# A change to a kernel

A Trainium2 kernel in raw Bass. Each change is traced through the code before it is run; then its result is given, and at the end why.

## The inputs

From the reference program:

~~~python
kernel_name = 'mk_macaron_d1_jaxref_r8_037da5'
~~~

The reference program's inputs, by name, type and shape:

~~~text
L0_attn_hidden_states: float32 [16, 256, 128]
L0_attn_W_qkv: float32 [128, 512]
L0_attn_W_g: float32 [128, 256]
L0_attn_W_proj: float32 [256, 128]
L0_attn_decay: float32 [8]
L0_ffn_Wq: float32 [128, 128]
L0_ffn_bq: float32 [128]
L0_ffn_Wk: float32 [128, 128]
L0_ffn_bk: float32 [128]
L0_ffn_Wv: float32 [128, 128]
L0_ffn_bv: float32 [128]
L0_ffn_Wo: float32 [128, 128]
L0_ffn_bo: float32 [128]
L0_ffn_router_w: float32 [128, 1]
L0_ffn_router_b: float32 [1]
L0_ffn_W1: float32 [4, 128, 512]
L0_ffn_b1: float32 [4, 512]
L0_ffn_W2: float32 [4, 512, 128]
L0_ffn_b2: float32 [4, 128]
L0_ffn_ln1_g: float32 [128]
L0_ffn_ln1_b: float32 [128]
L0_ffn_ln2_g: float32 [128]
L0_ffn_ln2_b: float32 [128]
~~~

## The kernel

This version passes the check below. Parts that the changes do not touch are left out, as marked.

~~~python
import numpy as np
import concourse.bass as bass
from concourse import mybir
from contextlib import ExitStack
FP32 = mybir.dt.float32
FP32R = mybir.dt.float32r
INT32 = mybir.dt.int32
BF16 = mybir.dt.bfloat16
ALU = mybir.AluOpType
ACT = mybir.ActivationFunctionType
AX = mybir.AxisListType
P = 128
BATCH, SEQ, DM = 16, 256, 128
TT = SEQ // P
LN_EPS = 1e-5
NH, HD = 16, 8
GROUPS, GH = 4, 4
NE, DFF = 4, 512
CHUNKS = NE * DFF // P
CPE = DFF // P
SCALE = HD ** -0.5
RH, RK, RV, RGROUPS = 8, 16, 32, 4
QK_DIM, V_DIM, SCALE_BASE, GN_EPS = 128, 256, 512.0, 1e-5
MAGIC = 0x5F3759DF
TILE = 256
TILES = BATCH + NE - 1
SEEN = 11
# ... lines 28 to 34 stand in the diff
RING = 8
ROW = 2 * DM + 1
XT_RING = 9
VC = 32
PAIR = GH * VC + VC // 2
def ffn_selectors():
    sel = np.zeros((P, GROUPS, 4, P), np.float32)
    for g in range(GROUPS):
        for j in range(GH):
            for d in range(HD):
                p = (g * GH + j) * HD + d
                for kind, parts in enumerate(((0, 1), (2,), (0, 2), (1,))):
                    for part in parts:
                        sel[p, g, kind, 32 * j + HD * part + d] = 1.0
# ... lines 49 to 60 left out
def rotary_tables():
    f = np.float32
    half = QK_DIM // 2
# ... lines 64 to 66 left out
    inv_freq = f(1.0) / f(10000.0) ** (np.arange(half, dtype=f) / f(half))
    angle = pos[:, None] * inv_freq[None, :]
    sin, cos = np.sin(angle), np.cos(angle)
    sign = np.tile(np.array([-1.0, 1.0], f), half)[:, None]
# ... lines 71 to 74 left out
def constants():
# ... lines 76 to 84 left out
    tile_rows = np.tile(np.arange(TILES, dtype=np.float32) * TILE, (P, 1))
# ... lines 86 to 92 left out
def packed(A):
    A = dict(A)
    columns = A.pop("W_qkv").T
    A["W_qkv"] = np.concatenate([spread_heads(columns[0:QK_DIM]), spread_heads(columns[QK_DIM:2 * QK_DIM]), columns[2 * QK_DIM:]], 0).T
    A["Wo"] = pair_heads(A["Wo"])
    A["w_att"] = np.concatenate([A.pop(n) for n in ("Wq", "Wk", "Wv", "Wo")], 1)
    A["bias_rows"] = np.concatenate([A.pop("b1").reshape(CHUNKS, P), A.pop("bq")[None], A.pop("bk")[None], pair_heads(A["bv"])[None]], 0)
    A["vecs"] = np.concatenate([A.pop(n).reshape(-1) for n in ("bv", "bo", "ln1_g", "ln1_b", "ln2_g", "ln2_b", "router_w", "router_b")])
    return A
def wait(eng, sem, value):
    if isinstance(value, int) and value <= 0:
        return
    eng.wait_ge(sem, value)
def build(nc, A):
    ctx = ExitStack()
    with ctx:
        def sb(name, shape, dt=FP32):
            return ctx.enter_context(nc.sbuf_tensor(name, shape, dt))
        def sem(name):
            return ctx.enter_context(nc.semaphore(name))
        xs = sb("xs", [P, BATCH, TT, DM])
        rows = sb("rows", [P, BATCH, TT, ROW])
        x1_all, resid, row_token = rows[:, :, :, 0:DM], rows[:, :, :, DM:2 * DM], rows[:, :, :, 2 * DM:ROW]
        stage = rows[:].rearrange("p b t c -> p (b t c)")[:, 0:2048]
# ... lines 117 to 119 left out
        n_tok = n_row + TILES + NE
# ... lines 121 to 124 left out
        tile_rows, round_up = small[0:1, n_row:n_row + TILES], small[0:1, n_row + TILES:n_row + TILES + NE]
# ... lines 126 to 128 left out
        sel_att = small[:, P + 1:n_att]
        eidx = small[:, n_att:n_tri].rearrange("p (t e) -> p t e", t=TT)
        ident_r = sb("ident_r", [P, P], FP32R)
# ... lines 132 to 142 stand in the diff
        bv_b, bo_b, g1_b, b1_b, g2_b, b2_b, rw_b = (vecs[:, n * P:(n + 1) * P] for n in range(7))
        rb_b = vecs[:, 7 * P:7 * P + 1]
        eps_col = sb("eps_col", [P, 1])
# ... lines 146 to 149 left out
        s_nat = sb("s_nat", [P, TT, DM])
        sT = sb("sT", [P, SEQ])
        qk = sb("qk", [P, 2, SEQ])
# ... lines 153 to 167 left out
        token_bufs = sb("token_bufs", [P, 9, TT, DM])
        y1, n1, xt1, rprod = (token_bufs[:, n] for n in range(4))
        bv_rep = token_bufs[:, 8, 0, :]
        probs_flat = probs[:].rearrange("p r t q -> p (r t q)")
        xs_flat = xs[:].rearrange("p b t d -> p (b t d)")
# ... lines 173 to 179 stand in the diff
        pos_f = sb("pos_f", [P, TT, NE])
        pos_all = sb("pos_all", [P, BATCH, TT], INT32)
        tick = sb("tick", [1, 128])
        tl_i = sb("tl_i", [1, 2, NE], INT32)
        tl_f = sb("tl_f", [1, 2, NE])
        tl_g = sb("tl_g", [1, 3, TILES])
        tl_r = sb("tl_r", [1, 2, TILES])
        tile_at = sb("tile_at", [1, 2, TILES], INT32)
        te_i = sb("te_i", [1, 2, NE], INT32)
        te_f = sb("te_f", [1, 2, NE])
        te_g = sb("te_g", [1, 3, EARLY])
        te_r = sb("te_r", [1, 2, EARLY])
# ... lines 192 to 194 left out
        later_rows = sb("later_rows", [1, TILES])
# ... lines 196 to 214 left out
        wproj = sb("wproj", [P, 2, DM])
# ... lines 216 to 239 left out
        xt = [m.rearrange("p (t c) -> p t c", t=TT) for m in
# ... lines 241 to 248 left out
        x_mid = nc.dram_tensor("x_mid", (BATCH * SEQ, DM), FP32, kind="Internal").ap()
        w_pack = nc.dram_tensor("w_pack", (NE, P, PACK), FP32, kind="Internal").ap()
        decay_rows = nc.dram_tensor("decay_rows", (RH, P, 513), FP32, kind="Internal").ap()
        duo = [ctx.enter_context(nc.psum_tensor(f"duo{n}", [P, 1024], FP32)) for n in range(4)]
        bank = [duo[n // 2][:, (n % 2) * 512:(n % 2) * 512 + 512] for n in range(8)]
        score_duo, prob_duo = duo[0], duo[1]
        score_bank, prob_bank = bank[0:2], bank[2:4]
        pv_bank, bank_a, bank_b, bank_c = bank[4], bank[5], bank[6], bank[7]
        ld_x, ld_xs, ld_xr, ld_b, ld_a, ld_c = sem("ld_x"), sem("ld_xs"), sem("ld_xr"), sem("ld_b"), sem("ld_a"), sem("ld_c")
        wr_ready, rhi_ready, rlo_ps = sem("wr_ready"), sem("rhi_ready"), sem("rlo_ps")
        ld_w, ld_e, ld_r, ld_d, sel_ready = sem("ld_w"), sem("ld_e"), sem("ld_r"), sem("ld_d"), sem("sel_ready")
        set_dve, set_pe, set_act, set_pool, set_prow, set_scr = sem("set_dve"), sem("set_pe"), sem("set_act"), sem("set_pool"), sem("set_prow"), sem("set_scr")
        prep_ln, ln1, ln2 = sem("prep_ln"), sem("ln1"), sem("ln2")
        seed = {"ln2": sem("seed_ln2")}
        neg_mean = {"prep": sem("neg_mean_prep"), "ln1": sem("neg_mean_ln1")}
        ln_sem = {"prep": prep_ln, "ln1": ln1, "ln2": ln2}
        sT_ps, sT_ready = sem("sT_ps"), sem("sT_ready")
        qk_ps, hi_ready, lo_ready = sem("qk_ps"), sem("hi_ready"), sem("lo_ready")
        v_ps, v_ready, va_ready, vb_ready = sem("v_ps"), sem("v_ready"), sem("va_ready"), sem("vb_ready")
        resid_ready, last_scaled = sem("resid_ready"), sem("last_scaled")
        ex_ps, ex_ready = sem("ex_ps"), sem("ex_ready")
        score_ps, max_done, m_ps, q2_ready = sem("score_ps"), sem("max_done"), sem("m_ps"), sem("q2_ready")
        prob_ps, exp_done, pv_done = sem("prob_ps"), sem("exp_done"), sem("pv_done")
        un_ready, att_ps, att_ready = sem("un_ready"), sem("att_ps"), sem("att_ready")
        attT_ps, attT_ready, wo_ps, y1_ready = sem("attT_ps"), sem("attT_ready"), sem("wo_ps"), sem("y1_ready")
        x1_ready, router, pos_ps, pos_ready, sorted_out = sem("x1_ready"), sem("router"), sem("pos_ps"), sem("pos_ready"), sem("sorted_out")
# ... lines 275 to 283 stand in the diff
        rqk_ps, rot_ready, rqk_ready, heads_ready = sem("rqk_ps"), sem("rot_ready"), sem("rqk_ready"), sem("heads_ready")
        rv_ps, rv_ready, z_ps, th_ready, gz_ready = sem("rv_ps"), sem("rv_ready"), sem("z_ps"), sem("th_ready"), sem("gz_ready")
        rs_ps, ret_ready, ro_ps = sem("rs_ps"), sem("ret_ready"), sem("ro_ps")
        oT_ready, on_ps, sq_ready, on_ready = sem("oT_ready"), sem("on_ps"), sem("sq_ready"), sem("on_ready")
        yr_ready, yT_ps, yT_ready, pr_ps, xr_done = sem("yr_ready"), sem("yT_ps"), sem("yT_ready"), sem("pr_ps"), sem("xr_done")
# ... lines 289 to 307 left out
        def slots(first, last):
            return range(first, last + 1)
        def at(b, base):
            return bass.ds(b - base, 1)
# ... lines 312 to 315 left out
        def is_last(b, base):
            return isinstance(b, int) and b == base + BATCH - 1
        def drained(i, base):
# ... lines 319 to 324 stand in the diff
            return pv_bank if k < EARLY else bank[4 + k % 2]
        def heads_bank(b):
            return bank[5] if final(b) else bank[6]
        def tokens_bank(b):
            return bank[4] if final(b) else bank[6]
        def output_bank(b):
            return (bank[7] if b == BATCH - 3 else bank[2]) if late(b) else bank[4]
        @block.sync
        def _(sp):
            xv = A["x"].rearrange("b (t p) d -> p b t d", p=P)
            sp.dma_start(xs[:, 0:2], xv[:, 0:2]).then_inc(ld_x, 16)
            sp.dma_start(bias_rows, A["bias_rows"]).then_inc(ld_b, 16)
            sp.dma_start(small[:], A["c_small"]).then_inc(ld_b, 16)
            sp.dma_start(w_att[:].rearrange("p n d -> p (n d)"), A["w_att"]).then_inc(ld_a, 16)
# ... lines 339 to 344 stand in the diff
            sp.dma_start(sinT[:].rearrange("p a t -> p (a t)"), A["c_sin"]).then_inc(ld_r, 16)
            sp.dma_start(wqkv[:], A["W_qkv"]).then_inc(ld_r, 16)
            sp.dma_start(wg[:], A["W_g"]).then_inc(ld_r, 16)
            sp.dma_start(wproj[:], A["W_proj"].rearrange("(a p) d -> p a d", p=P)).then_inc(ld_r, 16)
            sp.dma_start(dec[:, 0:1], A["decay"].rearrange("(h a) -> h a", a=1)).then_inc(ld_r, 16)
            sp.wait_ge(set_zero, 2)
            def clear_rows(n):
# ... lines 352 to 371 stand in the diff
            def experts(ph):
                first = ph * TILES
                def row_of(k):
# ... lines 375 to 377 left out
                def load_x(k):
                    n = first + k
                    wait(sp, yo_out[(n - XT_RING) % 3], 32 * ((n - XT_RING) // 3 + 1))
# ... lines 381 to 383 left out
                    if k == EARLY:
                        sp.wait_ge(sorted_out, (ph + 1) * 16 * (BATCH - SEEN) * TT)
                    sp.dma_start(xt[k % XT_RING], x_sorted[ph][bass.ds(row, TILE), :].rearrange("(t p) c -> p t c", p=P)).then_inc(xt_in[n % XT_RING], 16)
                def load_w(k):
                    n = first + k
                    wait(sp, up_ps, 4 * (n - 2))
# ... lines 390 to 397 stand in the diff
                    load_w(k)
                for k in range(3, EARLY):
                    load_x(k)
                    load_w(k)
                sp.wait_ge(tiles_ready, (ph + 1) * TILE_STEPS)
                load_x(EARLY)
                load_w(EARLY)
                load_x(EARLY + 1)
                for k in range(EARLY + 1, TILES):
                    if k + 1 < TILES:
                        load_x(k + 1)
                    load_w(k)
                for n in range(3):
                    sp.wait_ge(yo_out[n], 32 * ((first + TILES - 1 - n) // 3 + 1))
            experts(0)
            xm = x_mid.rearrange("(b t p) d -> p b t d", t=TT, p=P)
# ... lines 414 to 420 stand in the diff
            pe.wait_ge(ld_b, N_LDB)
            pe.transpose(bank_a[:, 0:CHUNKS + 3], bias_rows, ident[0:CHUNKS + 3, 0:CHUNKS + 3]).then_inc(set_pe, 1)
            turn = {}
# ... lines 424 to 427 left out
            idle_turns(2, bank[3])
# ... lines 429 to 449 left out
            def expand(b, g):
# ... lines 451 to 453 left out
                for n in range(2):
                    half = o[:, n * SEQ:(n + 1) * SEQ]
                    pe.matmul(half, sel_r[:, g, 2 * n, :], qk_hi[:, n, :], start=True, stop=False)
                    last = pe.matmul(half, sel_r[:, g, 2 * n + 1, :], qk_lo[:, n, :], start=False, stop=True)
# ... lines 458 to 466 left out
            def score_burst(b, h, b2, h2, first, second, turned=None):
                if first:
# ... lines 469 to 471 left out
                if second:
                    if h2 % GH == 0:
                        pe.wait_ge(q2_ready, b2 * 4 + h2 // GH + 1)
                    if turned == 1:
                        pe.wait_ge(max_done, (b2 + 1) * (NH // 2))
                    wait(pe, exp_done, b2 * (NH // 2) + h2 // 2 - (1 if turned else 0))
                banks = score_bank if turned is not None and turned % 2 else prob_bank
                for t in range(TT):
                    for n in range(2):
                        if first:
# ... lines 482 to 484 left out
                    for n in range(2):
                        if second:
                            last = shifted_part(b2, h2 + n, t, banks)
# ... lines 488 to 496 left out
            def weigh_values(b, g):
# ... lines 498 to 504 left out
                half, second = g // 2, g % 2
                into = pv_bank[:, half * SEQ:(half + 1) * SEQ]
                for t in range(TT):
                    for j in range(GH):
                        first = P * second + VC * j
                        last = pe.matmul(into[32 * j:32 * j + 32, :], v_st[:, half, t, first:first + VC], probs[:, (g * GH + j) % RING, t, :],
                                         start=(t == 0 and not second), stop=(t == TT - 1 and second == 1), skip_group_check=True)
                last.then_inc(pv_done, 1)
            def att_to_tokens(b):
                pe.wait_ge(un_ready, b * 2 + 2)
                o = take("b", att_ready, b + 1)
                for t in range(TT):
                    for half in range(2):
                        last = pe.transpose(o[:, (2 * t + half) * P:(2 * t + half + 1) * P], att_un[:, half, t * P:(t + 1) * P], ident[:])
# ... lines 519 to 531 left out
            def position(b, base):
# ... lines 533 to 538 left out
                for t in range(TT):
                    last = pe.matmul(o, ones_b[:], counts[:, t, :].unsqueeze(1).to_broadcast([P, TT, NE]), start=False, stop=True, skip_group_check=True)
# ... lines 541 to 549 left out
            def tiles(ph):
                first, base = ph * TILES, ph * BATCH
                def x_to_dims(k):
                    n = first + k
                    pe.wait_ge(xt_in[n % XT_RING], 16 * (n // XT_RING + 1))
                    if k == 0:
# ... lines 556 to 562 stand in the diff
                def up(k):
                    n = first + k
# ... lines 565 to 574 stand in the diff
                        pe.wait_ge(early_ready, ph * EARLY_STEPS + 13)
                        pe.wait_ge(un_ready, 2 * (base + BATCH))
                    if k == EARLY:
                        pe.wait_ge(tiles_ready, (ph + 1) * TILE_STEPS)
                    e = pe.value_load(tile_at[0:1, 1, k:k + 1], min_val=0, max_val=NE - 1)
                    pe.wait_ge(h_ready, 4 * n + 4)
                    wait(pe, z_ready, n if k <= EARLY else n - 1)
                    for t in range(TT):
                        for c in range(CPE):
                            last = pe.matmul(sum_bank(k)[:, t * P:(t + 1) * P], hid[:, n % 2, c, t * P:(t + 1) * P],
                                             w2[:, bass.ds(e * CPE + c, 1), :], start=(c == 0), stop=(c == CPE - 1))
                    last.then_inc(down_ps, 1)
                return x_to_dims, up, down
            def experts(ph, attend):
                base = ph * BATCH
                x_to_dims, up, down = tiles(ph)
                attend(base + 16, slots(0, 4))
                if ph == 0:
                    pe.wait_ge(ld_e, N_LDE)
# ... lines 594 to 615 left out
                for k in range(5, TILES + 1):
                    if k + 1 < TILES:
                        x_to_dims(k + 1)
                    if k < TILES:
                        up(k)
                    down(k - 1)
            def phase(base):
# ... lines 623 to 625 left out
                def body(i, part=range(PAIRS)):
# ... lines 627 to 632 left out
                    for p in part:
# ... lines 634 to 642 left out
                        if isinstance(i, int) and i == base and p in FIRST_IDLE[base // BATCH]:
                            idle_turns(FIRST_IDLE[base // BATCH][p], bank[3] if p < 5 else pv_bank)
# ... lines 645 to 690 left out
            def retention():
# ... lines 692 to 706 left out
                def tokens_times(o, m):
                    for t in range(TT):
                        half, cols = o[:, t * SEQ:(t + 1) * SEQ], slice(t * P, (t + 1) * P)
# ... lines 710 to 732 left out
                def gates(b):
                    wait(pe, xr_done, b - 3)
                    tokens_times(bank[4], 2).then_inc(z_ps, 1)
# ... lines 736 to 762 left out
                def values(b):
                    pe.wait_ge(rot_ready, b * 2 + 2)
                    tokens_times(bank[5], 3).then_inc(rv_ps, 1)
# ... lines 766 to 771 left out
                def take_rounded(b):
                    pe.wait_ge(rhi_ready, b + 1)
                    pe.matmul(bank[7][:, 0:SEQ], minus_r[:], rt_hi[:], start=False, stop=True, skip_group_check=True).then_inc(rlo_ps, 1)
# ... lines 775 to 832 left out
            pe.wait_ge(yo_ready, TILES)
# ... lines 834 to 856 left out
        def _(act):
            act.preload_act_table_set("natural_log_exp_and_others")
            act.wait_ge(set_pe, 1)
            act.activation(bias_cols[:], bank_a[:, 0:CHUNKS + 3], ACT.Copy).then_inc(set_act, 1)
# ... lines 861 to 867 left out
            def out_sT(b):
                act.wait_ge(sT_ps, b + 1)
                wait(act, v_ps, b)
                act.activation(sT[:], bank_b[:, 0:SEQ], ACT.Copy).then_inc(sT_ready, 1)
# ... lines 872 to 877 left out
            def out_v(b):
                act.wait_ge(v_ps, b + 1)
                wait(act, vb_ready, b)
                act.activation(v_nat[:].rearrange("p a t d -> p t a d"), bank_b[:, 0:SEQ].rearrange("p (t a d) -> p t a d", t=TT, a=2), ACT.Copy).then_inc(v_ready, 1)
# ... lines 882 to 886 left out
            def shift_q(b, g):
                act.wait_ge(m_ps, b * 4 + g + 1)
                wait(act, prob_ps, (b - 1) * (NH // 2) + 2 * g + 2)
                act.activation(q2_st[:, g, :], (bank_a, bank_a, bank_c, bank_a)[g][:, 0:SEQ], ACT.Copy).then_inc(q2_ready, 1)
            def exp(b, h, turned=None):
# ... lines 892 to 894 left out
                duo_now = score_duo if turned is not None and turned % 2 else prob_duo
                act.activation(probs[:, h % RING:h % RING + 2, :, :], duo_now[:].rearrange("p (n t q) -> p n t q", n=2, t=TT),
                               ACT.Exp, scale=SCALE).then_inc(exp_done, 1)
            def out_pv(b, half):
                act.wait_ge(pv_done, b * GROUPS + 2 * half + 2)
                if half == 0:
                    wait(act, att_ps, b)
                act.activation(att_un[:, half, :], pv_bank[:, half * SEQ:(half + 1) * SEQ], ACT.Copy).then_inc(un_ready, 1)
            def out_attT(b, base):
                act.wait_ge(attT_ps, b + 1)
                wait(act, wo_ps, b)
                act.activation(attT[:], (bank_b if is_last(b, base) else bank_c)[:, 0:SEQ], ACT.Copy).then_inc(attT_ready, 1)
            def tiles(ph):
                first = ph * TILES
                def copy_x(k):
# ... lines 910 to 916 stand in the diff
                    for c in range(CPE):
                        act.wait_ge(up_ps, 4 * n + c + 1)
                        act.activation(hid[:, n % 2, c, :], bank[c][:, 0:SEQ], ACT.Relu,
                                       bias=wside[:, n % 3, c:c + 1]).then_inc(h_ready, 1)
                def normal(k):
                    n = first + k
                    act.wait_ge(ln2, n * 8 + 8)
                    wait(act, yo_ready, n - 1)
                    for t in range(TT):
                        last = act.activation(zn[:, n % 2, t, :], z[:, n % 3, t, :], ACT.Identity, bias=drop[:, n % 2, t:t + 1], scale=unit[:, n % 2, t:t + 1])
                    last.then_inc(zn_ready, 1)
                return copy_x, relu, normal
            def experts(ph, attend):
                base, first = ph * BATCH, ph * TILES
                copy_x, relu, normal = tiles(ph)
# ... lines 932 to 939 left out
                seeds(first, "ln2")
# ... lines 941 to 943 left out
                seeds(first + 1, "ln2")
# ... lines 945 to 947 left out
                for k in range(4, TILES + 2):
                    if k + 1 < TILES:
                        copy_x(k + 1)
                    seeds(first + k - 2, "ln2")
                    if k < TILES:
                        relu(k)
                    normal(k - 2)
            def phase(base):
                def body(i, part=range(PAIRS)):
                    for p in part:
# ... lines 958 to 988 left out
            def retention():
                act.wait_ge(x_back[0], 16)
                def out_tokens(b):
# ... lines 992 to 995 left out
                    act.activation(nrm, tokens_bank(b)[:].rearrange("p (t v) -> p t v", t=TT), ACT.Copy).then_inc(on_ready, 1)
                def gate_tanh(b):
                    act.wait_ge(z_ps, b + 1)
                    wait(act, gz_ready, b)
                    act.activation(tanh_z, bank[4][:].rearrange("p (t v) -> p t v", t=TT), ACT.Tanh, scale=0.5).then_inc(th_ready, 1)
                def out_gated(b):
                    act.wait_ge(yT_ps, b + 1)
                    wait(act, pr_ps, b)
                    act.activation(yT, output_bank(b)[:].rearrange("p (a t) -> p a t", a=2), ACT.Copy).then_inc(yT_ready, 1)
                def part_heads(b):
                    act.wait_ge(rqk_ready, b + 1)
                    wait(act, rs_ps, b * 2)
                    act.activation(q_heads[:], qk[:, 0, :], ACT.Copy).then_inc(heads_ready, 1)
                    for n in range(2):
                        act.activation(k_heads[:, n, :], qk[:, 1, :], ACT.Copy, scale=parity[:, n:n + 1]).then_inc(heads_ready, 1)
                def out_heads(b):
                    act.wait_ge(ro_ps, b * 2 + 2)
                    wait(act, on_ps, b)
                    act.activation(outT, heads_bank(b)[:].rearrange("p (a t) -> p a t", a=2), ACT.Copy).then_inc(oT_ready, 1)
                def out_values(b):
                    act.wait_ge(rv_ps, b + 1)
                    wait(act, ro_ps, b * 2)
                    act.activation(v_ret, bank[5][:].rearrange("p (t v) -> p t v", t=TT), ACT.Copy).then_inc(rv_ready, 1)
                def out_dims(b):
# ... lines 1020 to 1022 left out
                    act.activation(rt_hi[:], bank[7][:, 0:SEQ], ACT.Copy).then_inc(rhi_ready, 1)
                def out_rest(b):
                    act.wait_ge(rlo_ps, b + 1)
                    act.activation(rt_lo[:], bank[7][:, 0:SEQ], ACT.Copy).then_inc(rT_ready, 1)
# ... lines 1027 to 1072 left out
        def _(dve):
# ... lines 1074 to 1077 left out
            dve.memset(took_to[:, NE:NE + 1], float(EARLY * TILE)).then_inc(set_dve, 1)
            dve.memset(bv_rep, 1.0).then_inc(set_bv, 1)
            dve.wait_ge(ld_x, 16)
            def later_setup(part):
# ... lines 1082 to 1090 left out
                elif part == 4:
# ... lines 1092 to 1094 left out
                    dve.tensor_tensor(wv_cen[:].rearrange("p (h v) -> p h v", h=RH), wv_heads,
                                      wv_mean[:].unsqueeze(2).to_broadcast([P, RH, RV]), ALU.add).then_inc(set_dve, 1)
# ... lines 1097 to 1118 left out
            def layer_norm_end(b, which, part, src=None, dst=None):
# ... lines 1120 to 1124 left out
                dve.wait_ge(done, b * 8 + 4 + part)
# ... lines 1126 to 1131 left out
            def split_qk(b):
                for n in range(2):
# ... lines 1134 to 1136 left out
                    dve.scalar_tensor_tensor(qk_lo[:, n, :], bank_b[:, n * SEQ:(n + 1) * SEQ], bias_cols[:, CHUNKS + n:CHUNKS + n + 1],
                                             qk_hi[:, n, :].bitcast(FP32), ALU.add, ALU.subtract).then_inc(lo_ready, 1)
            def maximum(b, h):
# ... lines 1140 to 1143 left out
                rows = mx[:, g % 2, :, :].rearrange("p t (j c) -> p j t c", c=32)[:, j:j + 2, :, 3 * HD]
# ... lines 1145 to 1147 left out
            def normalize(b):
# ... lines 1149 to 1153 left out
                dve.tensor_tensor(att.rearrange("p t (n d) -> p (t n) d", d=HD), m[:, :, 0:HD],
                                  rsum[:].unsqueeze(2).to_broadcast([P, TT * NH, HD]), ALU.mult).then_inc(att_ready, 1)
# ... lines 1156 to 1163 left out
            def last_scale(b):
                s = ln_scratch["ln1"]
                dve.wait_ge(ln1, b * 8 + 4)
                for t in range(TT):
                    dve.scalar_tensor_tensor(n1[:, t, :], y1[:, t, :], s["mv"][:, t, 0:1], g1_b, ALU.subtract, ALU.mult).then_inc(last_scaled, 1)
# ... lines 1169 to 1212 left out
            def early_table(ph, n):
# ... lines 1214 to 1229 left out
                elif n in (6, 7, 8):
                    e = n - 6
                    step = dve.tensor_scalar(te_g[:, e, :], tile_rows[:, 0:EARLY], last[:, e:e + 1], jump[:, e:e + 1], ALU.is_ge, ALU.mult)
                elif n == 9:
                    step = dve.tensor_tensor(te_r[:, 0, :], tile_rows[:, 0:EARLY], te_g[:, 0, :], ALU.add)
                elif n == 10:
                    step = dve.tensor_tensor(te_r[:, 1, :], te_r[:, 0, :], te_g[:, 1, :], ALU.add)
                elif n == 11:
                    step = dve.tensor_tensor(tile_at[:, 0, 0:EARLY], te_r[:, 1, :], te_g[:, 2, :], ALU.add)
                elif n == 12:
                    step = dve.tensor_scalar(tile_at[:, 1, 0:EARLY], tile_at[:, 0, 0:EARLY], 12, None, ALU.logical_shift_right)
                elif n == 13:
                    step = dve.tensor_scalar(took_to[:, 1:NE], last[:, 0:NE - 1], float(EARLY * TILE), None, ALU.min)
                elif n == 14:
                    step = dve.tensor_tensor(took[:], took_to[:, 1:NE + 1], took_to[:, 0:NE], ALU.subtract)
                elif n == 15:
                    step = dve.scalar_tensor_tensor(skip[:, 0:NE - 1], took[:, 1:NE], float(REGION), took[:, 0:NE - 1], ALU.add, ALU.subtract)
                else:
                    step = dve.tensor_scalar(later_rows[:, 0:TILES - EARLY], tile_rows[:, 0:TILES - EARLY], took_to[:, 1:2], None, ALU.add)
                step.then_inc(early_ready, 1)
            def tile_table(ph, part):
                up_to, n_tiles = tl_i[:, 0, :], tl_i[:, 1, :]
                jump, last = tl_f[:, 0, :], tl_f[:, 1, :]
                slot, left = tile_rows[:, 0:TILES - EARLY], slice(EARLY, TILES)
                for n in part:
# ... lines 1255 to 1262 left out
                    elif n == 2:
                        step = dve.scalar_tensor_tensor(last, n_tiles, float(TILE), took[:], ALU.mult, ALU.subtract)
# ... lines 1265 to 1271 left out
                    elif n == 9:
                        step = dve.tensor_tensor(tl_r[:, 0, left], later_rows[:, 0:TILES - EARLY], tl_g[:, 0, left], ALU.add)
# ... lines 1274 to 1278 left out
                        step = dve.tensor_scalar(tile_at[:, 1, left], tile_at[:, 0, left], 12, None, ALU.logical_shift_right)
                    elif n == 13:
                        step = dve.tensor_scalar(tile_at[:, 1, left], tile_at[:, 1, left], NE - 1, None, ALU.min)
# ... lines 1282 to 1294 stand in the diff
                    dve.wait_ge(xb_ready, n + 1)
                    dve.tensor_tensor(z[:, n % 3], sum_bank(k)[:, 0:SEQ].rearrange("p (t d) -> p t d", t=TT), xb[:, n % 3], ALU.add).then_inc(z_ready, 1)
                    dve.wait_ge(z_ready, n + 1)
                    layer_norm(n, "ln2", lambda t: z[:, n % 3, t, :], None)
                    dve.wait_ge(ln2, n * 8 + 2)
                    layer_norm_moments(n, "ln2")
                def moments(k):
                    n = first + k
                    for part in range(4):
                        layer_norm_end(n, "ln2", part)
                def finish(k):
                    n = first + k
                    dve.wait_ge(zn_ready, n + 1)
                    dve.tensor_tensor(zn[:, n % 2], zn[:, n % 2], g2_b.unsqueeze(1).to_broadcast([P, TT, P]), ALU.mult).then_inc(zg_ready, 1)
# ... lines 1309 to 1318 stand in the diff
                add_ffn(0)
                attend(base + 17, slots(3, 4))
                moments(0)
                attend(base + 17, slots(5, 5))
                add_ffn(1)
# ... lines 1324 to 1326 left out
                moments(1)
                add_ffn(2)
                attend(base + 18, slots(1, 3))
                attend(base + 18, slots(4, 7))
                finish(0)
                moments(2)
                add_ffn(3)
# ... lines 1334 to 1347 stand in the diff
                def body(i, part=range(PAIRS)):
                    def x_tile(t):
                        return xs[:, at(i + 2, base), t, :]
                    for p in part:
# ... lines 1352 to 1405 left out
            def retention():
# ... lines 1407 to 1409 left out
                for m, w in enumerate((wqkv[:, 0:256], wqk_sw[:], wg[:], wv_cen[:])):
                    dve.wait_ge(wr_ready, m + 1)
                    dve.tensor_tensor(wr_lo[:, m, :], w, wr_hi[:, m, :].bitcast(FP32), ALU.subtract).then_inc(wr_ready, 1)
# ... lines 1413 to 1420 left out
                def normalized(b, t):
# ... lines 1422 to 1424 left out
                    dve.tensor_scalar(s_nat[:, t, :], xs[:, at(b, 0), t, :], mv_r[:, t, 0:1],
                                      rs["rln"]["v"][:, t:t + 1], ALU.subtract, ALU.mult).then_inc(rln, 1)
# ... lines 1427 to 1448 left out
                def add_output(b):
                    dve.wait_ge(pr_ps, b + 1)
                    xb = xs[:, at(b, 0), :, :]
                    dve.tensor_tensor(xb, output_bank(b)[:, 0:SEQ].rearrange("p (a t d) -> p a t d", a=1, t=TT), xb, ALU.add).then_inc(xr_done, 1)
# ... lines 1453 to 1527 left out
        def _(pool):
# ... lines 1529 to 1537 left out
            def fills():
                pool.memset(v_st[:], 0.0).then_inc(set_pool, 1)
                pool.wait_ge(set_pool, 2)
                for half in range(2):
                    last = pool.memset(v_place(half, slice(HD, HD + 1)), 1.0)
# ... lines 1543 to 1545 left out
                pool.memset(blank.rearrange("p (n c) -> p n c", c=ROW)[:, :, 2 * DM:ROW], 1.0).then_inc(set_zero, 1)
# ... lines 1547 to 1550 left out
            def wide(v):
                return v.unsqueeze(1).to_broadcast([P, TT, P])
# ... lines 1553 to 1573 left out
            def place_v(b, half):
                if half == 0:
                    pool.wait_ge(v_ready, b + 1)
                wait(pool, pv_done, (b - 1) * GROUPS + 2 + 2 * half)
                src = v_nat[:, half, :, :].rearrange("p t (a j d) -> p (t a) j d", a=2, j=GH)
                pool.tensor_tensor(v_place(half, slice(0, HD)), src, ones_wide[:, 0:GH, :].unsqueeze(1).to_broadcast([P, 2 * TT, GH, HD]), ALU.mult).then_inc((va_ready, vb_ready)[half], 1)
# ... lines 1580 to 1584 left out
            def route_product(b, base):
                pool.wait_ge(x1_ready, b * 2 + 2)
                wait(pool, router, (b - 1) * 8 + 2)
                pool.tensor_tensor(rprod[:].unsqueeze(1), x1_all[:, at(b, base), :, :],
                                   rw_b.unsqueeze(1).unsqueeze(1).to_broadcast([P, 1, TT, P]), ALU.mult).then_inc(router, 1)
            beats = [0]
            def beat():
                beats[0] += 1
                return pool.tensor_tensor(tick[:, beats[0]:beats[0] + 1], ones_wide[0:1, 0, 0:1], ones_wide[0:1, 0, 0:1], ALU.mult)
# ... lines 1594 to 1596 left out
            def sort_out(b, base, bursts=None):
# ... lines 1598 to 1600 left out
                beat()
                if b == base:
                    pool.wait_ge(rows_zero[b // BATCH], 16)
                    beat()
                for t in range(TT):
                    if bursts is not None:
                        pool.wait_ge(prob_ps, bursts + t)
# ... lines 1608 to 1613 stand in the diff
                        place_v(i, 0)
                    if live(i, base) and live(i - 4, base):
                        sort_out(i - 4, base, (i - 1) * (NH // 2) + 6)
                    if live(i + 2, base):
# ... lines 1618 to 1627 left out
                    elif live(i - 2, base):
                        rstd(i - 2, "ln1")
                        wait(pool, x1_ready, (i - 2) * 2)
                        normalise(i - 2, "ln1", lambda t: y1[:, t, :], lambda t: n1[:, t, :], i - 1 - base // BATCH)
                        make_x1(i - 2, base)
                        route_product(i - 2, base)
# ... lines 1634 to 1639 stand in the diff
                        pool.wait_ge(tokens_set, 1)
                    if live(i - 3, base) and not live(i + 1, base):
                        sort_out(i - 3, base)
# ... lines 1643 to 1658 stand in the diff
                                                yo[:, n % 3, t, :], None, bounds_check=BATCH * SEQ - 1, oob_is_err=False).then_inc(yo_out[n % 3], 16)
                return add_b2, deliver
            def experts(ph, attend):
                base = ph * BATCH
                add_b2, deliver = tiles(ph)
                add_b2(0)
                attend(base + 16)
                add_b2(1)
                add_b2(2)
                attend(base + 17)
                add_b2(3)
                attend(base + 18)
# ... lines 1671 to 1677 stand in the diff
                    done, start, src, eps = {"rln": (rln, b * 8 + 4, mv_r[:, :, 1], eps_ln[:]),
                                             "gn": (gn, b * 5 + 1, ssq[:], eps_gn[:])}[which]
                    pool.wait_ge(done, start)
# ... lines 1681 to 1683 left out
                def gated(b):
# ... lines 1685 to 1687 left out
                    pool.tensor_tensor(y_ret, nrm, rows[:, at(b, 0), :, 0:SEQ], ALU.mult).then_inc(yr_ready, 1)
                def add_rotated(b):
                    pool.wait_ge(rot_ready, b * 2 + 2)
                    wait(pool, heads_ready, b * 3)
                    pool.tensor_tensor(qk[:], rot_a, rot_b, ALU.add).then_inc(rqk_ready, 1)
# ... lines 1693 to 1720 left out
INPUTS = {
# ... lines 1722 to 1724 left out
    "L0_ffn_router_b": "router_b", "L0_ffn_W1": "W1", "L0_ffn_b1": "b1", "L0_ffn_W2": "W2", "L0_ffn_b2": "b2",
    "L0_ffn_ln1_g": "ln1_g", "L0_ffn_ln1_b": "ln1_b", "L0_ffn_ln2_g": "ln2_g", "L0_ffn_ln2_b": "ln2_b",
}
def kernel(**inputs):
# ... lines 1729 to 1736 left out
    aps["out"] = nc.dram_tensor("out", (BATCH, SEQ, DM), FP32, kind="ExternalOutput").ap()
# ... lines 1738 to 1740 left out
~~~

## The check

Each version is built for the chip and then run in the instruction-level simulator with its race detector on. The run must end, and the outputs must be finite and agree with the reference within bounds. A version can fail by a data race, a semaphore race, a deadlock, NaN or inf, wrong values, a read of memory that it has not written, or a refusal by the build. The simulator fills memory that was never written with NaN and refuses most reads of bytes that still belong to an earlier tile. The race detector takes semaphore waits and drains, with what follows from them, as order. Queue order serves between TensorE's matmuls and transposes, except in the row-tile case below; on another engine it does not order a compute instruction's write after an earlier compute instruction's read, whatever the distance. It also counts as data races, when nothing orders them, two engines on one PSUM bank and 32-partition quadrant, reads included; two matmuls from different row tiles of one tiling mode into one bank and quadrant; and two Pool instructions in which different Q7 cores both read or both write the same 16 partitions, the cores being counted from each operand's start partition. A wait on an engine's compute instruction covers its earlier compute instructions. Most reads of SBUF or PSUM bytes last written under another tensor's name are refused, padding included.

## Change 1, to the kernel above

~~~diff
--- before.py
+++ after.py
@@ -28,7 +28,8 @@
 EARLY = SEEN - NE + 1
 REGION = BATCH * SEQ
 ROWS = NE * REGION + 8 * P
-PACK = CPE + DM
+PACK = 2 * DFF + CPE + DM
+WHOLE = EARLY
 TILE_STEPS = 14
 EARLY_STEPS = 17
 PAIRS = NH // 2
@@ -132,11 +133,12 @@
         sel_r = sb("sel_r", [P, GROUPS, 4, P], FP32R)
         w_att = sb("w_att_sb", [P, 4, P])
         wq, wk, wv, wo = (w_att[:, n, :] for n in range(4))
-        wbuf = sb("wbuf", [P, 3, DFF])
+        wbuf = sb("wbuf", [P, 3, 2 * DFF], FP32R)
         wside = sb("wside", [P, 3, CPE + DM])
         w2 = sb("w2", [P, CHUNKS, P])
         dm = sb("dm", [P, RH, 384])
         dm_flat = dm[:].rearrange("p h n -> p (h n)")
+        w1_stage = dm_flat[:, 0:2048]
         bias_rows = dm_flat[0:CHUNKS + 3, 2048:2176]
         bias_cols = sb("bias_cols", [P, CHUNKS + 3])
         vecs = sb("vecs_sb", [P, 7 * P + 1])
@@ -173,7 +175,8 @@
         hid = xs_flat[:, 0:2048].rearrange("p (n c q) -> p n c q", n=2, c=CPE)
         xb = xs_flat[:, 2816:3584].rearrange("p (n t d) -> p n t d", n=3, t=TT)
         zn, yo = token_bufs[:, 4:6], token_bufs[:, 6:9]
-        x_dims = sb("x_dims", [P, 2, SEQ])
+        x_hi = sb("x_hi", [P, 2, SEQ], FP32R)
+        x_lo = sb("x_lo", [P, 2, SEQ], FP32R)
         tri_b = sb("tri_b", [P, P], BF16)
         ones_b = sb("ones_b", [P, P], BF16)
         counts = sb("counts", [P, TT, NE], BF16)
@@ -275,9 +278,9 @@
         early_ready, sorted_early = sem("early_ready"), sem("sorted_early")
         cnt_ps, tiles_ready, x_back, row_ready, tokens_set = sem("cnt_ps"), sem("tiles_ready"), [sem(f"x_back{n}") for n in range(2)], sem("row_ready"), sem("tokens_set")
         set_zero, rows_zero = sem("set_zero"), [sem(f"rows_zero{n}") for n in range(2)]
-        pk_out = sem("pk_out")
+        pk_hi, pk_ready, pk_half, pk_out = sem("pk_hi"), sem("pk_ready"), sem("pk_half"), sem("pk_out")
         xt_in, wt_in, yo_out = [sem(f"xt_in{n}") for n in range(XT_RING)], [sem(f"wt_in{n}") for n in range(3)], [sem(f"yo_out{n}") for n in range(3)]
-        xT_ps, xd_ready, xb_ready = sem("xT_ps"), sem("xd_ready"), sem("xb_ready")
+        xT_ps, xd_ready, xlo_ready, xb_ready = sem("xT_ps"), sem("xd_ready"), sem("xlo_ready"), sem("xb_ready")
         up_ps, h_ready, down_ps, z_ready, zn_ready, zg_ready, yo_ready = sem("up_ps"), sem("h_ready"), sem("down_ps"), sem("z_ready"), sem("zn_ready"), sem("zg_ready"), sem("yo_ready")
         rln, gn, set_bv, rsum_ready = sem("rln"), sem("gn"), sem("set_bv"), sem("rsum_ready")
         rT_ps, rT_ready = sem("rT_ps"), sem("rT_ready")
@@ -319,6 +322,8 @@
             return isinstance(i, int) and i == base + BATCH
         def ahead(i, base):
             return isinstance(i, int) and i < base
+        def lo_count(ph, k):
+            return ph * (TILES - WHOLE) + k - WHOLE + 1
         def rows_bank(k):
             return bank_c if k < EARLY else bank[6 + k % 2]
         def sum_bank(k):
@@ -339,6 +344,7 @@
             sp.dma_start(stage[:, 0:2048], A["c_sel_ffn"]).then_inc(ld_c, 16)
             sp.dma_start(vecs[:], A["vecs"].partition_broadcast(P)).then_inc(ld_w, 16)
             sp.dma_start(xs[:, 2:4], xv[:, 2:4]).then_inc(ld_xs, 16)
+            sp.dma_start(w1_stage.rearrange("p (e n) -> p e n", e=NE), A["W1"].rearrange("e d n -> d e n")).then_inc(ld_e, 16)
             sp.dma_start(w2[:].rearrange("p (e c) n -> p e c n", e=NE), A["W2"].rearrange("e (c p) n -> p e c n", p=P)).then_inc(ld_e, 16)
             sp.dma_start(xs[:, 4:BATCH], xv[:, 4:BATCH]).then_inc(ld_xr, 16)
             sp.dma_start(cosT[:].rearrange("p a t -> p (a t)"), A["c_cos"]).then_inc(ld_r, 16)
@@ -352,20 +358,25 @@
                 sp.dma_start(x_sorted[n].rearrange("(p n) c -> p (n c)", p=P).rearrange("p (n w) -> p n w", w=8 * ROW),
                              blank.unsqueeze(1).to_broadcast([P, ROWS // (8 * P), 8 * ROW])).then_inc(rows_zero[n], 16)
             for e in range(NE):
-                sp.dma_start(w_pack[e, :, CPE:PACK], A["b2"][e].partition_broadcast(P)).then_inc(pk_out, 16)
+                sp.dma_start(w_pack[e, :, 2 * DFF + CPE:PACK], A["b2"][e].partition_broadcast(P)).then_inc(pk_out, 16)
             sp.wait_ge(set_act, 1)
-            sp.dma_start(w_pack[:, :, 0:CPE].rearrange("e p n -> p e n"),
+            sp.dma_start(w_pack[:, :, 2 * DFF:2 * DFF + CPE].rearrange("e p n -> p e n"),
                          bias_cols[:, 0:CHUNKS].rearrange("p (e n) -> p e n", e=NE)).then_inc(pk_out, 16)
             sp.wait_ge(ld_r, 6 * 16)
             clear_rows(0)
+            sp.wait_ge(pk_ready, 1)
+            sp.dma_start(w_pack[0:2, :, 0:2 * DFF].rearrange("e p n -> p e n"), wbuf[:, 0:2, :].bitcast(FP32)).then_inc(pk_half, 16)
             sp.wait_ge(set_pe, 1)
             sp.wait_ge(set_prow, 1)
             sp.dma_start(decay_rows[:, :, 0:384], prow[:].unsqueeze(1).to_broadcast([RH, P, 384])).then_inc(set_scr, 16)
             sp.wait_ge(set_scr, 16)
+            sp.wait_ge(pk_ready, 2)
+            sp.dma_start(w_pack[2:4, :, 0:2 * DFF].rearrange("e p n -> p e n"), wbuf[:, 0:2, :].bitcast(FP32)).then_inc(pk_half, 16)
             for n, width in ((0, 256), (256, 128)):
                 moved = bass.AP(tensor=decay_rows.tensor, offset=P, ap=[[512, P], [P * 513, RH], [1, width]])
                 sp.dma_start(dm[:, :, n:n + width], moved).then_inc(ld_d, 16)
             clear_rows(1)
+            sp.wait_ge(pk_half, 32)
             sp.wait_ge(pk_out, 16 * (NE + 1))
             for n in range(2):
                 sp.wait_ge(rows_zero[n], 16)
@@ -390,8 +401,11 @@
                     wait(sp, h_ready, 4 * (n - 2))
                     wait(sp, xb_ready, n - 2)
                     e = expert_of(k)
-                    sp.dma_start(wbuf[:, n % 3, :], A["W1"][bass.ds(e, 1), :, :].rearrange("e d n -> d (e n)")).then_inc(wt_in[n % 3], 16)
-                    sp.dma_start(wside[:, n % 3, :], w_pack[bass.ds(e, 1), :, :].rearrange("e p n -> p (e n)")).then_inc(wt_in[n % 3], 16)
+                    if k < WHOLE:
+                        sp.dma_start(rows[:, n % 3, :, 0:256], A["W1"][bass.ds(e, 1), :, :].rearrange("e d (t m) -> d (e t) m", t=TT)).then_inc(wt_in[n % 3], 16)
+                    else:
+                        sp.dma_start(wbuf[:, n % 3, :].bitcast(FP32), w_pack[bass.ds(e, 1), :, 0:2 * DFF].rearrange("e p n -> p (e n)")).then_inc(wt_in[n % 3], 16)
+                    sp.dma_start(wside[:, n % 3, :], w_pack[bass.ds(e, 1), :, 2 * DFF:PACK].rearrange("e p n -> p (e n)")).then_inc(wt_in[n % 3], 16)
                 sp.wait_ge(early_ready, ph * EARLY_STEPS + 13)
                 for k in range(3):
                     load_x(k)
@@ -414,7 +428,7 @@
             sp.dma_start(xs[:, 0:2], xm[:, 0:2]).then_inc(x_back[0], 16)
             sp.dma_start(xs[:, 2:BATCH], xm[:, 2:BATCH]).then_inc(x_back[1], 16)
             experts(1)
-        N_LDB, N_LDE = 2 * 16, 16
+        N_LDB, N_LDE = 2 * 16, 2 * 16
         SET_ATT, SET_DVE = 6, 29
         @block.tensor
         def _(pe):
@@ -556,7 +570,11 @@
                         pe.wait_ge(y1_ready, base + BATCH - 1)
                     if k == EARLY:
                         pe.wait_ge(y1_ready, base + BATCH)
-                    wait(pe, xd_ready, n if k < EARLY else n - 1)
+                    held = k - 1 if k < EARLY else k - 2
+                    if held < WHOLE:
+                        wait(pe, xd_ready, first + held + 1)
+                    else:
+                        pe.wait_ge(xlo_ready, lo_count(ph, held))
                     for t in range(TT):
                         last = pe.transpose(rows_bank(k)[:, t * P:(t + 1) * P], xt[k % XT_RING][:, t, 0:DM], ident[:])
                     last.then_inc(xT_ps, 1)
@@ -565,10 +583,20 @@
                     if k == 0:
                         pe.wait_ge(exp_done, (base + BATCH) * PAIRS)
                     pe.wait_ge(wt_in[n % 3], 32 * (n // 3 + 1))
-                    pe.wait_ge(xd_ready, n + 1)
+                    if k < WHOLE:
+                        pe.wait_ge(xd_ready, n + 1)
+                    else:
+                        pe.wait_ge(xlo_ready, lo_count(ph, k))
                     for c in range(CPE):
                         wait(pe, h_ready, 4 * (n - 1) + c + 1)
-                        pe.matmul(bank[c][:, 0:SEQ], wbuf[:, n % 3, c * P:(c + 1) * P], x_dims[:, n % 2, :], start=True, stop=True).then_inc(up_ps, 1)
+                        o = bank[c][:, 0:SEQ]
+                        hi, lo = (wbuf[:, n % 3, m * DFF + c * P:m * DFF + (c + 1) * P] for m in range(2))
+                        if k < WHOLE:
+                            pe.matmul(o, rows[:, n % 3, c // 2, c % 2 * P:c % 2 * P + P], qk[:, n % 2, :], start=True, stop=True).then_inc(up_ps, 1)
+                        else:
+                            pe.matmul(o, lo, x_hi[:, n % 2, :], start=True, stop=False)
+                            pe.matmul(o, hi, x_lo[:, n % 2, :], start=False, stop=False)
+                            pe.matmul(o, hi, x_hi[:, n % 2, :], start=False, stop=True).then_inc(up_ps, 1)
                 def down(k):
                     n = first + k
                     if k == 0:
@@ -910,7 +938,7 @@
                     n = first + k
                     act.wait_ge(xT_ps, n + 1)
                     wait(act, up_ps, 4 * (n - 1))
-                    act.activation(x_dims[:, n % 2, :], rows_bank(k)[:, 0:SEQ], ACT.Copy).then_inc(xd_ready, 1)
+                    act.activation((qk if k < WHOLE else x_hi)[:, n % 2, :], rows_bank(k)[:, 0:SEQ], ACT.Copy).then_inc(xd_ready, 1)
                 def relu(k):
                     n = first + k
                     wait(act, down_ps, n - 1)
@@ -1282,13 +1310,11 @@
                     step.then_inc(tiles_ready, 1)
             def tiles(ph):
                 first = ph * TILES
-                def late_b2(k):
+                def split_x(k):
                     n = first + k
-                    dve.wait_ge(xt_in[n % XT_RING], 16 * (n // XT_RING + 1))
-                    dve.wait_ge(wt_in[n % 3], 32 * (n // 3 + 1))
-                    dve.wait_ge(z_ready, n - 2)
-                    dve.tensor_tensor(xb[:, n % 3], xt[k % XT_RING][:, :, 0:DM],
-                                      wside[:, n % 3, CPE:].unsqueeze(1).to_broadcast([P, TT, DM]), ALU.add).then_inc(xb_ready, 1)
+                    dve.wait_ge(xd_ready, n + 1)
+                    dve.wait_ge(up_ps, 4 * (n - 1))
+                    dve.tensor_tensor(x_lo[:, n % 2, :], rows_bank(k)[:, 0:SEQ], x_hi[:, n % 2, :].bitcast(FP32), ALU.subtract).then_inc(xlo_ready, 1)
                 def add_ffn(k):
                     n = first + k
                     dve.wait_ge(down_ps, n + 1)
@@ -1309,10 +1335,10 @@
                     wait(dve, yo_out[n % 3], 32 * (n // 3))
                     dve.wait_ge(zg_ready, n + 1)
                     dve.tensor_tensor(yo[:, n % 3], zn[:, n % 2], xt[k % XT_RING][:, :, DM:2 * DM], ALU.add).then_inc(yo_ready, 1)
-                return late_b2, add_ffn, moments, finish
+                return split_x, add_ffn, moments, finish
             def experts(ph, attend):
                 base = ph * BATCH
-                late_b2, add_ffn, moments, finish = tiles(ph)
+                split_x, add_ffn, moments, finish = tiles(ph)
                 attend(base + 16, slots(0, 5))
                 attend(base + 16, slots(6, 7))
                 attend(base + 17, slots(0, 2))
@@ -1334,14 +1360,14 @@
                 tile_table(ph, range(TILE_STEPS))
                 finish(1)
                 for k in range(5, TILES + 2):
+                    if k + 1 < TILES:
+                        split_x(k + 1)
                     moments(k - 2)
                     if k <= TILES:
                         add_ffn(k - 1)
                     if k == 5:
                         finish(2)
                     finish(k - 2)
-                    if k < TILES:
-                        late_b2(k)
             def phase(base):
                 if base:
                     dve.tensor_copy(counts[:], start_counts)
@@ -1608,6 +1634,20 @@
                         beat()
                     pool.indirect_dma_start(x_sorted[b // BATCH], bass.IndirectOffsetOnAxis(pos_all[:, b - base, t:t + 1], 0),
                                             rows[:, b - base, t, :], None).then_inc(sorted_early if b - base < SEEN else sorted_out, 16)
+            PACK_AT = {1: (0, 0, 0), 2: (0, 1, 0), 3: (0, 0, 1), 4: (0, 1, 1), 6: (1, 0, 0), 7: (1, 1, 0), 8: (1, 0, 1), 9: (1, 1, 1)}
+            def pack(half, n, part):
+                whole = w1_stage[:, (2 * half + n) * DFF:(2 * half + n + 1) * DFF]
+                if part == 0:
+                    if n == 0 and half == 0:
+                        pool.wait_ge(ld_e, N_LDE)
+                    if n == 0 and half == 1:
+                        pool.wait_ge(pk_half, 16)
+                    pool.tensor_copy(wbuf[:, n, 0:DFF], whole).then_inc(pk_hi, 1)
+                else:
+                    pool.wait_ge(pk_hi, 2 * half + 2)
+                    last = pool.tensor_tensor(wbuf[:, n, DFF:2 * DFF], whole, wbuf[:, n, 0:DFF].bitcast(FP32), ALU.subtract)
+                    if n == 1:
+                        last.then_inc(pk_ready, 1)
             def phase(base):
                 def body(i):
                     if live(i, base):
@@ -1634,6 +1674,8 @@
                         own_row(i - 2, base)
                     if live(i, base):
                         place_v(i, 1)
+                    if i in PACK_AT:
+                        pack(*PACK_AT[i])
                     if i == 3:
                         pool.wait_ge(sel_ready, 1)
                         pool.tensor_copy(row_token.bitcast(INT32), tokens.bitcast(INT32)).then_inc(tokens_set, 1)
@@ -1643,16 +1685,19 @@
                 return body
             def tiles(ph):
                 first = ph * TILES
-                def add_b2(k):
+                def add_b2(k, finished=None):
                     n = first + k
+                    if finished is not None:
+                        pool.wait_ge(yo_ready, first + finished + 1)
                     pool.wait_ge(xt_in[n % XT_RING], 16 * (n // XT_RING + 1))
                     pool.wait_ge(wt_in[n % 3], 32 * (n // 3 + 1))
                     wait(pool, z_ready, n - 2)
                     pool.tensor_tensor(xb[:, n % 3], xt[k % XT_RING][:, :, 0:DM], wide(wside[:, n % 3, CPE:]), ALU.add).then_inc(xb_ready, 1)
-                def deliver(k):
+                def deliver(k, awaited=False):
                     n = first + k
-                    pool.wait_ge(yo_ready, n + 1)
-                    beat()
+                    if not awaited:
+                        pool.wait_ge(yo_ready, n + 1)
+                        beat()
                     home = x_mid if ph == 0 else A["out"].rearrange("b s d -> (b s) d")
                     for t in range(TT):
                         pool.indirect_dma_start(home, bass.IndirectOffsetOnAxis(xt[k % XT_RING][:, t, 2 * DM:ROW].bitcast(INT32), 0),
@@ -1671,7 +1716,10 @@
                 add_b2(4)
                 deliver(0)
                 deliver(1)
-                for k in range(2, TILES):
+                for k in range(5, TILES):
+                    add_b2(k, k - 3)
+                    deliver(k - 3, True)
+                for k in range(TILES - 3, TILES):
                     deliver(k)
             def retention():
                 def rsqrt(which, b):
~~~

### Trace

1. Hunks in order.
- Constants: PACK = 1024+4+128 = 1156. WHOLE = EARLY.
- `wbuf` grows to [P,3,1024] FP32R. `w1_stage` is `dm_flat[:, 0:2048]`.
- `x_dims` is replaced by `x_hi` and `x_lo`, both FP32R [P,2,256].
- New semaphores: `pk_hi`, `pk_ready`, `pk_half`, `xlo_ready`. New helper: `lo_count`.
- SP: W1 is staged on `ld_e`. W1 pairs go to `w_pack` in two halves. `load_w` splits at WHOLE; early tiles put W1 into `rows[:, n % 3, :, 0:256]`. N_LDE becomes 32.
- PE: `x_to_dims` waits through `held`. `up` has an fp32 form on `rows`/`qk` and a three-product form on `wbuf`, `x_hi`, `x_lo`.
- ACT: `copy_x` writes `qk` or `x_hi`.
- DVE: `late_b2` is removed, `split_x` added and called in the main loop.
- Pool: `pack` runs at slots 1–4 and 6–9. `add_b2` takes over tiles 5–18, and `deliver` is interleaved.

2. Constants. SEEN = 11 and NE = 4, so EARLY = 11-4+1 = 8 and WHOLE = 8. TILES = 16+4-1 = 19. `lo_count(0, 8)` = 1, `lo_count(0, 18)` = 11, and `lo_count(1, 8)` = 12. The scheme therefore expects 11 increments of `xlo_ready` per phase, the first of them for tile 8.

3. Packing. Slots 1 and 2 copy the high parts of experts 0 and 1, taking `pk_hi` to 2. Slots 3 and 4 wait for 2 and subtract; slot 4 raises `pk_ready` to 1. SP then sends `w_pack[0:2]`. Is `wbuf` rewritten at slot 6 while that DMA reads? `pool.wait_ge(pk_half, 16)` precedes the copy, and 16 is the full count of the only `pk_half` DMA issued so far. The second is issued only after `pk_ready` 2, raised at slot 9, after that Pool wait, so no mixed count can satisfy it. Slots 8 and 9 wait for `pk_hi` 4. Closed.

4. Is `dm` overwritten under `w1_stage`? The `dm` loads follow `sp.wait_ge(pk_ready, 2)`, raised by the last Pool subtraction, and a wait on it covers the earlier ones. `w1_stage` holds 4*512 = 2048 columns and `bias_rows` begins at 2048, so they are disjoint. Users of `ld_d` and of `prow` stand in omitted lines, so the effect of delaying those transfers is not judged.

5. The SP read-back of `w_pack` follows `pk_half` 32 and `pk_out` 80. The bitcast to FP32 on both sides keeps these HWDGE copies from being casts; the Trainium skill, on DMA, says that a float32r destination always casts and that casting needs the GpSimd queue. Closed.

6. Early W1 in `rows`. For n = 3, slot 0 is reused after `up_ps` 4, hence after `up(0)`. Each load writes columns 0 to 255 of both t rows, so the token column is spared. Two DMAs raise `wt_in` by 32, which matches `32 * (n // 3 + 1)`. The wait that keeps the first load behind the sorting DMAs of batches 0 to 2 would be in lines 381 to 383, left out.

7. Pool loop. `add_b2(5, 2)` waits `yo_ready` for tile 2, then `deliver(2, True)`. DVE performs `finish(2)` at k = 5. `add_ffn(5)` comes at k = 6 and needs `xb_ready` of tile 5, which depends only on `finish(2)`. At the end, `add_b2(18, 15)` needs `finish(15)`, done at DVE k = 17, and `add_ffn(18)` comes at k = 19. After `deliver(0)` and `deliver(1)`, deliveries 2..15 and then 16..18 cover every tile. No cycle appears among these.

8. ACT writes. `act.activation((qk if k < WHOLE else x_hi)[:, n % 2, :], ...)`: tiles 0 to 7 go to `qk`, and `x_hi[:, 0]` is first written by tile 8. In phase 0, n = k, so tile 9 gives `x_hi[:, 1]` its first write.

9. DVE calls. The loop is `for k in range(5, TILES + 2):` with `if k + 1 < TILES: split_x(k + 1)`. First trips: k = 5 gives `split_x(6)`, k = 6 gives `split_x(7)`, k = 7 gives `split_x(8)`. The last is k = 17 with `split_x(18)`. That is 13 calls, against the 11 of step 2. Does a condition on WHOLE hide in the function? Its printed body has none: it waits on `xd_ready` and `up_ps` and performs the subtraction.

10. First call in numbers. `split_x(6)`, phase 0, n = 6: wait `xd_ready` 7, then `up_ps` 20. ACT's copy of tile 6 provides the first by writing `qk[:, 0]`; `up(4)` provides the second. Then
`dve.tensor_tensor(x_lo[:, n % 2, :], rows_bank(k)[:, 0:SEQ], x_hi[:, n % 2, :].bitcast(FP32), ALU.subtract)`
reads `x_hi[:, 0, :]`. Who wrote those bytes? `x_hi` is a new tensor of its own; its only printed writer is `copy_x` with k >= 8. Could `copy_x(8)` have run already? It waits `xT_ps` 9. `x_to_dims(8)` stands in PE trip k = 7, behind `down(5)` of trip k = 6, which comes before `up(7)`. ACT's `copy_x(8)` is itself in ACT trip k = 7, after `relu(6)` and `normal(4)`. `normal(4)` waits `ln2` for tile 4, and those moments come from DVE trip k = 6, after `split_x(6)` in the same queue. So `copy_x(8)` cannot precede `split_x(6)` on any schedule: the operand has never been written and holds NaN.

11. What follows from the two extra increments? `up(8)` waits `xlo_ready` 1, which `split_x(6)` already supplied. Its matmuls on `x_hi[:, 0]` and `x_lo[:, 0]` thus have no printed wait ordering them after `copy_x(8)` and `split_x(8)`. That is a data race, and the poisoned `x_lo` could enter the product.

12. A second race lies in PSUM. `rows_bank(6)` and `rows_bank(7)` are both `bank_c`. `x_to_dims(7)` has held = 6 < 8 and waits only `xd_ready` 7, the same count that releases `split_x(6)`. PE may write `bank_c` while DVE reads it; the Trainium skill's PSUM page counts two engines on one bank and quadrant at once as a collision. This is detected only at the later of the two accesses. `x_to_dims(7)` sits behind `up(5)` and `down(4)`, whereas `split_x(6)` needs only `up(4)` and tile 6's copy, so the DVE read is likely to come first.

13. Operand legality. The subtraction has one PSUM and one SBUF input on VectorE; Pool's pack touches SBUF only; each three-product group starts with `start=True` in one bank. No refusal is visible here.

14. Weighing. The unwritten read at `split_x(6)` is certain on every schedule and occurs in the first phase. The `bank_c` and tile 8 races follow from the same two surplus calls and are met afterwards, or near the same time. The NaN in `x_lo` is a consequence of the unwritten read. The forecast is a failure by a read of never-written `x_hi`, with a data race as the nearest alternative.

Verdict before the run: it reads memory that it has not written, or goes out of bounds (chance of passing: 4 in 100).

### Result

The version read memory that it had not written, or went out of bounds.

~~~text
RuntimeError: Attempt to read data for sbuf tensor x_hi (id: 39) accessed memory that's uninitialized
~~~

## Why change 1 failed

Another version passed the same check. Against the failing version:

~~~diff
--- before.py
+++ after.py
@@ -1360,7 +1360,7 @@
                 tile_table(ph, range(TILE_STEPS))
                 finish(1)
                 for k in range(5, TILES + 2):
-                    if k + 1 < TILES:
+                    if WHOLE <= k + 1 < TILES:
                         split_x(k + 1)
                     moments(k - 2)
                     if k <= TILES:
~~~

The rule is in the check: a version can fail when memory never written is read. The code decides that it is. The loop `for k in range(5, TILES + 2):` guards `split_x` only with `if k + 1 < TILES:`, so its first call, at k = 5, is `split_x(6)`. EARLY = 11 - 4 + 1 = 8, so WHOLE = 8 and `copy_x(6)` writes `qk`, not `x_hi`. `split_x(6)` waits for `xd_ready` 7 and `up_ps` 20, then reads `x_hi[:, 0, :]`. The first printed writer of that half is `copy_x(8)`, which follows `normal(4)` on ACT; `normal(4)` needs `moments(4)`, which follows `split_x(6)` on DVE. The order is certain, and the message names `x_hi`.

The repair, `if WHOLE <= k + 1 < TILES:`, drops the calls for tiles 6 and 7. The remaining calls, 8 to 18, number 11, as `lo_count` assumes. It is a cure: it also removes two surplus `xlo_ready` increments.

A chip could be harmed (not run). With the surplus, `up(8)` may pass its wait on the count of `split_x(6)` and use a wrong `x_lo`. `split_x(6)` may also read `bank_c` while `x_to_dims(7)` writes it, which the PSUM page calls a collision.

The trace in hindsight. Step 10 decided it, with step 9's count of 13 calls against 11. The result settles that `x_hi` was read before it was written; the message names no instruction, and the code places that read at `split_x(6)`.

Step 11 is false in "no printed wait ordering them after `copy_x(8)`": `up(8)` waits for `h_ready` 29, from `relu(7)`, which ACT issues after `copy_x(8)`. Only `split_x(8)` is left unordered.

Step 7 is false in "depends only on `finish(2)`": `add_b2(5)` also waits on `xt_in`, `wt_in` and `z_ready` 3.

Step 12 is false in "waits only `xd_ready` 7", since `x_to_dims(7)` also waits on `xt_in`, and in "needs only `up(4)` and tile 6's copy", since `split_x(6)` also stands behind `add_ffn(3)`, `tile_table` and `finish(1)` in the DVE queue.

The races on `x_lo` (step 11) and `bank_c` (step 12) are absent from the passing version, since tiles 6 and 7 are no longer split. Steps 4 and 6 left points open on left-out lines.

To carry over. When a change gives late tiles a different buffer and count, run the first trip of every engine's loop and check that its call range matches both the buffer's writer and the count that the waits assume.
